# A change to a kernel

A Trainium2 kernel in raw Bass. Each change is traced through the code before it is run; then its result is given, and at the end why.

## The inputs

From the reference program:

~~~python
kernel_name = 'mk_xattn_seq_d4_seqx_r8_741e6a'
~~~

The reference program's inputs, by name, type and shape:

~~~text
x: float32 [8, 256, 256]
ctx_1024: float32 [8, 1601, 128]
pos_1xS: int32 [1, 256]
mask_BxS2_bk0: bool [8, 1601]
mask_BxS_ik0: int32 [8, 256]
L0_xattn_ln_q_g: float32 [256]
L0_xattn_ln_q_b: float32 [256]
L0_xattn_Wq: float32 [256, 1024]
L0_xattn_Wkv: float32 [128, 2048]
L0_xattn_Wo: float32 [1024, 256]
L0_xattn_attn_gate: float32 [1]
L0_xattn_ln_ff_g: float32 [256]
L0_xattn_ln_ff_b: float32 [256]
L0_xattn_W1: float32 [256, 1024]
L0_xattn_W2: float32 [1024, 256]
L0_xattn_ff_gate: float32 [1]
L1_xattn_ln_in_w: float32 [256]
L1_xattn_ln_post_attn_w: float32 [256]
L1_xattn_ln_post_cross_w: float32 [256]
L1_xattn_v_qkv: float32 [256, 768]
L1_xattn_l_qkv: float32 [256, 768]
L1_xattn_v_dense: float32 [256, 256]
L1_xattn_l_dense: float32 [256, 256]
L1_xattn_cq_w: float32 [256, 128]
L1_xattn_ckv_w: float32 [128, 256]
L1_xattn_cdense_w: float32 [128, 256]
L1_xattn_v_gate: float32 [256, 688]
L1_xattn_v_up: float32 [256, 688]
L1_xattn_v_down: float32 [688, 256]
L1_xattn_l_gate: float32 [256, 688]
L1_xattn_l_up: float32 [256, 688]
L1_xattn_l_down: float32 [688, 256]
L2_xattn_W_mem: float32 [256, 128]
L2_xattn_W_gate: float32 [256, 512]
L2_xattn_b_gate: float32 [256]
L2_xattn_norm_w: float32 [256]
L3_xattn_ln_q_g: float32 [256]
L3_xattn_ln_q_b: float32 [256]
L3_xattn_Wq: float32 [256, 1024]
L3_xattn_Wkv: float32 [128, 2048]
L3_xattn_Wo: float32 [1024, 256]
L3_xattn_attn_gate: float32 [1]
L3_xattn_ln_ff_g: float32 [256]
L3_xattn_ln_ff_b: float32 [256]
L3_xattn_W1: float32 [256, 1024]
L3_xattn_W2: float32 [1024, 256]
L3_xattn_ff_gate: float32 [1]
~~~

## The kernel

This version passes the check below. Parts that the changes do not touch are left out, as marked.

~~~python
# ... lines 1 to 3 stand in the diff
ALU = mybir.AluOpType
ACT = mybir.ActivationFunctionType
AX_X = mybir.AxisListType.X
AXES_XY = mybir.AxisListType.XY
F32 = mybir.dt.float32
I32 = mybir.dt.int32
U8 = mybir.dt.uint8
F32R = mybir.dt.float32r
P = 128
B = 8
Q = 256
D = 256
C = 128
S = 1601
NT = B * Q // P
KT = (S + P - 1) // P
SP = KT * P
# ... lines 21 to 25 left out
CHUNK = (S + 7) // 8 * 2
S_EVEN = 4 * CHUNK
SCORE_CHUNKS = [(c, min(BANK, S - c)) for c in range(0, S, BANK)]
EVEN_CHUNKS = [(c, CHUNK) for c in range(0, S_EVEN, CHUNK)]
TURN_GROUPS = [range(k, min(k + 4, KT)) for k in range(0, KT, 4)]
def by_bank(ps):
    return ps[:, :].rearrange("p (c k) -> p c k", k=BANK)[:, :, 0:CHUNK]
def by_chunk(sb):
    return sb[:, :].rearrange("p (c k) -> p c k", k=CHUNK)
# ... lines 35 to 44 left out
    def sb(self, name, shape, dt=F32):
        return self.ctx.enter_context(self.nc.sbuf_tensor(f"{self.name}_{name}", shape, dt))
    def ps(self, name, shape, dt=F32):
        return self.ctx.enter_context(self.nc.psum_tensor(f"{self.name}_{name}", shape, dt))
    def sem(self, name):
        self.sems.append(self.nc.alloc_semaphore(f"{self.name}_{name}"))
        return self.sems[-1]
    def block(self):
        return self.ctx.enter_context(self.nc.Block())
def load_phase(nc, st, io):
    with Phase(nc, "load") as ph:
# ... lines 56 to 70 left out
def tile_statistics(dve, st, j):
    return dve.bn_stats(st.stats[:, bass.ds(j, 1), :].squeeze(1), st.X[:, bass.ds(j, 1), :].squeeze(1))
def row_statistics(dve, chain, stats, rows, eps, rms, root_asked, root_taken):
    even, odd = stats[:, :, 1], stats[:, :, 4]
    chain(dve.tensor_tensor(rows[:, 2, :], even, odd, ALU.add))
    chain(dve.tensor_tensor(rows[:, 3, :], even, odd, ALU.subtract))
# ... lines 77 to 88 left out
class Chain:
    def __init__(self, eng, sem):
        self.eng, self.sem, self.count = eng, sem, 0
    def __call__(self, instruction):
        instruction.then_inc(self.sem, 1)
        self.count += 1
        self.wait()
    def add(self, n):
        self.count += n
    def wait(self):
        self.eng.wait_ge(self.sem, self.count)
class GatedWeights:
    def __init__(self, ph, st, io, name, heads, width, scale, gate):
        self.st, self.io, self.name, self.scale, self.gate = st, io, name, scale, gate
        self.wq = ph.sb("wq", [width, heads, D])
        self.wk = ph.sb("wk", [width, heads, C])
# ... lines 105 to 112 left out
    def load(self, sp):
        st, io, name = self.st, self.io, self.name
        sp.dma_start(self.wq[:, :, :], io[f"{name}_wq"]).then_inc(self.loaded, 16)
        sp.dma_start(self.wk[:, :, :], io[f"{name}_wk"]).then_inc(self.loaded, 16)
        sp.dma_start(self.g[:, 0:1], io[self.gate].to_broadcast([P, 1])).then_inc(self.wo_loaded, 16)
        sp.dma_start(st.Wo[:, :], io[f"{name}_wo"].rearrange("p t d -> p (t d)")).then_inc(self.wo_loaded, 16)
        sp.dma_start(st.Wv[:, :], io[f"{name}_wv"]).then_inc(self.wo_loaded, 16)
        sp.wait_ge(self.wo_loaded, 48)
    def tensor(self, pe):
        pe.wait_ge(self.loaded, 32)
        for n, (h0, f) in enumerate(self.groups):
            if n >= 4:
                pe.wait_ge(self.copied, n - 3)
            for i in range(4):
                ins = pe.matmul(self.prod[n % 4][:, i * C:(i + 1) * C], self.wq[:, h0 + i, f * P:(f + 1) * P],
                                self.wk[:, h0 + i, :], start=True, stop=True)
            ins.then_inc(self.made, 1)
    def scalar(self, act):
        for n, (h, f) in enumerate(self.groups):
            act.wait_ge(self.made, n + 1)
            act.activation(self.st.A[:, f, h * C:(h + 4) * C], self.prod[n % 4][:, :], ACT.Copy,
# ... lines 134 to 141 left out
class SplitWeights:
    def __init__(self, ph, st, io, make_pieces):
        self.io, self.pieces = io, make_pieces(ph, st)
        self.loaded = [ph.sem(f"piece{i}_loaded") for i in range(len(self.pieces))]
        self.hi_ready = ph.sem("hi_ready")
    def load(self, sp):
        for loaded, (inputs, staging, hi, lo) in zip(self.loaded, self.pieces):
            at = 0
            for name in inputs:
                source = self.io[name]
                source = source.rearrange("p a c -> p (a c)")
                sp.dma_start(staging[:, at:at + source.shape[1]], source).then_inc(loaded, 16)
                at += source.shape[1]
    def tensor(self, pe):
        pass
    def scalar(self, act):
        for loaded, (inputs, staging, hi, lo) in zip(self.loaded, self.pieces):
            act.wait_ge(loaded, 16 * len(inputs))
            act.activation(hi, staging, ACT.Copy).then_inc(self.hi_ready, 1)
    def gpsimd(self, pool):
        for i, (inputs, staging, hi, lo) in enumerate(self.pieces):
# ... lines 163 to 166 left out
def norm_phase(nc, st, io, name, kind, gain=None, shift=None, eps=0.0, beside=None, fresh=False):
    with Phase(nc, name) as ph:
# ... lines 169 to 233 left out
        def _(act):
# ... lines 235 to 244 left out
            with act.Fori(0, NT // 2) as i:
                for par in range(2):
                    j = 2 * i + par
                    act.wait_ge(turn_done, j + 3)
                    for f in range(2):
                        to = st.XT[:, f, bass.ts(j, P)]
                        src = turned[par][:, f * P:(f + 1) * P]
                        if kind == "ln":
                            ins = act.activation(to, src, ACT.Identity, scale=gs[:, 0, f:f + 1],
                                                 bias=gs[:, 1, f:f + 1])
# ... lines 255 to 259 left out
def memory_attention_phase(nc, st, io):
    with Phase(nc, "memory") as ph:
        ctxT = [ph.sb(f"ctxT{i}", [P, S_EVEN]) for i in range(2)]
# ... lines 263 to 276 left out
        ctx_loaded = [ph.sem(f"ctx_loaded{i}") for i in range(2)]
# ... lines 278 to 280 left out
        scored = ph.sem("scored")
# ... lines 282 to 303 left out
        def _(sp):
            def load(b, par):
                sp.dma_start(ctxT[par][:, :], io["ctxT"][bass.ds(b, 1), :, :].rearrange("a c s -> (a c) s")).then_inc(ctx_loaded[par], 16)
                sp.dma_start(ctx[par][:, :, :], io["ctx"][bass.ds(b, 1), :, :, :].rearrange("a p k c -> (a p) k c")).then_inc(ctx_loaded[par], 16)
# ... lines 308 to 318 left out
        def _(pe):
            pe.sem_inc(turned, 2 * NG)
            def scores(b, par, qt):
                pe.wait_ge(g_copied, b + 2)
                pe.wait_ge(maxed, 2 * b + qt + 1)
                for c, w in SCORE_CHUNKS:
                    ins = pe.matmul(ps_s[:, c:c + w], g_sb[par][:, qt * P:(qt + 1) * P], ctxT[par][:, c:c + w],
                                    start=True, stop=True)
                ins.then_inc(scored, 1)
            def make_g(b):
                pe.wait_ge(g_copied, b + 1)
                for f in range(2):
                    ins = pe.matmul(ps_g, st.A[:, f, 0:C], st.XT[:, f, bass.ts(b, Q)], start=(f == 0), stop=(f == 1))
# ... lines 332 to 354 left out
            def first():
                make_g(0)
                pe.wait_ge(ctx_loaded[0], 32)
                scores(0, 0, 0)
                make_g(1)
                scores(0, 0, 1)
                turn(0, 0, range(NG))
            def step(b, par, half, at_end):
                pe.wait_ge(ctx_loaded[par], 32 * (half + 1))
                scores(b, par, 0)
# ... lines 365 to 371 left out
                scores(b, par, 1)
                output(b - 1)
                turn(b, 0, range(NG))
            def last():
# ... lines 376 to 378 left out
            drive(pe, first, step, last)
        @block.vector
        def _(dve):
# ... lines 382 to 384 left out
            def rowmax(b, qt):
                dve.wait_ge(scored, 2 * b + qt + 1)
# ... lines 387 to 397 left out
            def finish(b, par):
# ... lines 399 to 403 left out
                for qt in range(2):
                    ins = dve.tensor_scalar(st.MC[:, bass.ds(2 * b + qt, 1), :].squeeze(1), ps_o[:, qt, :], inv[:, qt:qt + 1], None, ALU.mult)
# ... lines 406 to 417 left out
            def last():
                copy_turned(B - 1, 1, 1)
                finish(B - 1, 1)
            drive(dve, first, step, last)
        @block.scalar
        def _(act):
            act.sem_inc(g_copied, 1)
            act.sem_inc(turn_act, 1)
            def copy_g(b, par):
                act.wait_ge(g_made, b + 1)
                act.activation(g_sb[par][:, :], ps_g, ACT.Copy).then_inc(g_copied, 1)
            def exponential(b, par, qt):
                act.wait_ge(maxed, 2 * b + qt + 2)
                act.activation(probs[qt][:, :], probs[qt][:, :], ACT.Exp, scale=-1.0, bias=negmax[:, qt:qt + 1],
                               accum_out=rowsum[:, par, qt:qt + 1]).then_inc(exped, 1)
            def copy_turned(b, qt, par):
                for g in (0, 2):
                    tiles = TURN_GROUPS[g]
                    act.wait_ge(turned, NG * (2 * b + qt + 2) + g + 1)
                    act.activation(pT[par][:, tiles[0]:tiles[-1] + 1, qt * P:(qt + 1) * P],
                                   ps_t[0][:, :].rearrange("p (k q) -> p k q", q=P), ACT.Copy).then_inc(turn_act, 1)
            def copy_u(b):
                act.wait_ge(pv_done, b + 1)
                act.activation(u_sb[:, :], ps_u, ACT.Copy).then_inc(u_copied, 1)
# ... lines 442 to 455 left out
            def last():
                copy_turned(B - 1, 1, 1)
                copy_u(B - 1)
            drive(act, first, step, last)
def grouped_attention_phase(nc, st, io, name, heads, width):
    HG = P // width
    NJ = heads // HG
    J_ALL = B * NJ
    W = HG * Q
# ... lines 465 to 467 left out
    assert HG == 2 and NJ == 8 and V_PARTS == 7 and (NJ * KT) % 4 == 0
    FILLS_IN_LOOP = [{2: (0, 0), 5: (0, 1), 8: (0, 2)}, {8: (0, 6)}, {8: (1, 3)}, {}, {8: (2, 3)}, {}, {8: (3, 3)}, {}]
    FILLS_BEHIND = [[(0, 3), (0, 4), (0, 5)]] + [[(1 + j // 2, f) for f in ((4, 5, 6) if j % 2 else (0, 1, 2))]
                                                 for j in range(NJ - 2)] + [[]]
# ... lines 472 to 484 stand in the diff
        x_lo = ph.sb("x_lo", [P, 2, Q], F32R)
        a_hi = ph.sb("a_hi", [P, 2, HG * C], F32R)
        a_lo = ph.sb("a_lo", [P, 2, HG * C], F32R)
        wv_hi = [ph.sb(f"wv_hi{i}", [P, 2 * P], F32R) for i in range(2)]
        wv_lo = [ph.sb(f"wv_lo{i}", [P, 2 * P], F32R) for i in range(2)]
        g_hi = ph.sb("g_hi", [P, W], F32R)
        g_lo = ph.sb("g_lo", [P, W], F32R)
# ... lines 492 to 497 left out
        u_sb = ph.sb("u_sb", [P, Q])
        ps_s = [ph.ps(f"ps_s{i}", [P, BANK]) for i in range(4)]
        ps_x = ph.ps("ps_x", [P, BANK])
# ... lines 501 to 510 stand in the diff
        a_ready = ph.sem("a_ready")
        wv_ready = ph.sem("wv_ready")
        ctx_hi_ready = ph.sem("ctx_hi_ready")
        ctx_ready = ph.sem("ctx_ready")
# ... lines 515 to 517 left out
        scored = ph.sem("scored")
        taken = ph.sem("taken")
# ... lines 520 to 526 left out
        v_made = ph.sem("v_made")
# ... lines 528 to 534 left out
        dve_passed = ph.sem("dve_passed")
        act_passed = ph.sem("act_passed")
        pool_passed = ph.sem("pool_passed")
        block = ph.block()
# ... lines 539 to 544 stand in the diff
            for b in range(1, B - 1):
                for j in range(NJ):
                    slot(b, j, False, False)
            for j in range(NJ):
# ... lines 549 to 576 stand in the diff
                pool.wait_ge(exped, NG * J + 1)
                pool.sem_inc(pool_passed, 1)
                if not (first and j < 2):
                    pool.wait_ge(sums_made, J - 1)
                pool.tensor_tensor(both, p[:, 0:0 + 2, :], p[:, 2:2 + 2, :], ALU.add).then_inc(added_up, 1)
                for n, k in enumerate(range(4, 12, 2)):
                    pool.wait_ge(added_up, ADDS * J + n + 1)
                    pool.sem_inc(pool_passed, 1)
# ... lines 585 to 587 left out
                pool.sem_inc(pool_passed, 1)
                pool.tensor_tensor(one, one, other, ALU.add).then_inc(added_up, 1)
                pool.wait_ge(added_up, ADDS * J + 6)
                pool.sem_inc(pool_passed, 1)
# ... lines 592 to 623 stand in the diff
                    if j == 0:
                        pe.wait_ge(x_ready, b + 1)
                for i in heads_of:
                    steps = [(a, x, f) for a, x in ((a_hi, x_hi), (a_hi, x_lo), (a_lo, x_hi)) for f in range(2)]
                    for n, (a, x, f) in enumerate(steps):
                        ins = pe.matmul(ps_m[:, i * Q:(i + 1) * Q], a[:, f, i * C:(i + 1) * C], x[:, f, :],
                                        start=(n == 0), stop=(n == len(steps) - 1))
                if heads_of[-1] == HG - 1:
                    ins.then_inc(g_made, 1)
            def make_v(b, fill):
                i, part = fill
                n = FILLS * b + FILL_ORDER.index(fill)
                if part == 0:
                    pe.wait_ge(wv_ready, NJ // 2 * b + i + 1)
                pe.wait_ge(v_taken, n)
                for k in range(2 * part, min(2 * part + 2, KT)):
# ... lines 640 to 648 stand in the diff
                for k in PV_RUNS[run]:
                    w = min(P, S - k * P)
                    for i in range(HG):
                        head = j % 2 * P + i * width
# ... lines 653 to 666 left out
            def take_sums(J, j):
                pe.wait_ge(added_up, ADDS * (J + 1))
                for i in range(HG):
# ... lines 670 to 678 left out
            def slot(b, j, first, last):
                J = NJ * b + j
                started = not (first and j == 0)
                finishing = not (first and j < 2)
                ending = last and j == NJ - 1
# ... lines 684 to 694 stand in the diff
                        make_v(b, fills_in_loop[k])
                fills = list(FILLS_BEHIND[j])
                if started:
                    pe.wait_ge(exped, NG * J)
                    pe.wait_ge(v_taken, FILLS * b + V_PARTS * ((j - 1) // 2 + 1))
# ... lines 700 to 712 left out
                if not ending:
                    if finishing and not ahead:
                        pe.wait_ge(x_added, J - 1)
                    make_g(b + (j + 1) // NJ, J + 1, (j + 1) % NJ, [i for i in range(HG) if i not in ahead])
# ... lines 717 to 740 left out
        def _(dve):
            def running_max(J, j, k):
                tile = probs[j % 2][:, k, :]
                dve.wait_ge(taken, KT * J + k + 1)
# ... lines 745 to 753 left out
            def shift(J, j, n):
                tiles = GROUPS[n]
                s = probs[j % 2][:, (tiles[0]):(tiles[-1]) + 1, :]
                count = len(tiles)
                if n == 0:
                    dve.wait_ge(m_ready, J + 1)
                dve.tensor_tensor(s, s, ps_x[:, :].unsqueeze(1).to_broadcast([P, count, W]), ALU.subtract).then_inc(shifted, 1)
# ... lines 761 to 771 stand in the diff
            def normalise(J):
                dve.wait_ge(inverted, J + 1)
                dve.tensor_tensor(u_sb[:, :], ps_u[:, 0:Q], inv_rows[:, :], ALU.mult).then_inc(u_ready, 1)
            def add(J, b):
                dve.wait_ge(out_made, J + 1)
                x = st.X[:, bass.ds(2 * b, 2), :]
# ... lines 778 to 783 left out
            def slot(b, j, first, last):
                J = NJ * b + j
                started = not (first and j == 0)
                finishing = not (first and j < 2)
                ending = last and j == NJ - 1
                for k in range(KT):
                    running_max(J, j, k)
# ... lines 791 to 799 stand in the diff
                shift(J, j, 1)
                shift(J, j, 2)
                if started:
                    invert(J - 1)
# ... lines 804 to 809 left out
            dve.tensor_scalar(bias[:, :].rearrange("p (b k) -> p b k", k=KT),
                              mask_in[:, :].bitcast(U8).rearrange("p (b k) -> p b k", k=16)[:, :, 0:KT],
                              MASKED, -MASKED, ALU.mult, ALU.add).then_inc(bias_made, 1)
            dve.wait_ge(bias_made, 1)
# ... lines 814 to 824 stand in the diff
            add(J - 2, B - 1)
            invert(J - 1)
            normalise(J - 1)
            add(J - 1, B - 1)
            take_statistics(J - 1, B - 1)
        @block.scalar
        def _(act):
# ... lines 832 to 838 stand in the diff
                act.activation(s, s, ACT.Exp).then_inc(exped, 1)
            def take_v(b, fill):
                i, part = fill
                tiles = min(2, KT - 2 * part)
                w = min(P, S - 2 * part * P)
                act.wait_ge(v_made, FILLS * b + FILL_ORDER.index(fill) + 1)
                act.activation(v_sb[i % 2][0:w, 2 * part:2 * part + tiles, :],
                               ps_v[0:w, 0:2 * P * tiles].rearrange("p (k c) -> p k c", c=2 * P),
                               ACT.Copy).then_inc(v_taken, 1)
# ... lines 848 to 856 stand in the diff
                ending = last and j == NJ - 1
                fills_in_loop = FILLS_IN_LOOP[j]
# ... lines 859 to 875 stand in the diff
                    g_high(J + 1)
                if FILLS_BEHIND[j]:
# ... lines 878 to 885 stand in the diff
    NP = heads // 2
    NJ = heads // HG
    P_ALL, J_ALL = B * NP, B * NJ
    PAD = P // HG
    VW = width + 1
    SCALE = width ** -0.5
    W = CHUNK
    ROWS = 80
    M0 = 96
    assert PAD == 4 * width and NP == 8 and len(EVEN_CHUNKS) == 4 and KT == 13 and len(TURN_GROUPS) == 4
    PIECES = [range(0, 4), range(4, 7), range(7, 10), range(10, KT)]
    PIECE_AT = [{2: 2, 6: 3}, {6: 0, 11: 1}]
# ... lines 898 to 900 left out
    with Phase(nc, name) as ph:
        flat_a = st.A[:, :, :].rearrange("p a c -> p (a c)")
        k_hi = flat_a[:, 0:S_EVEN].bitcast(F32R)
        k_lo = flat_a[:, S_EVEN:2 * S_EVEN].bitcast(F32R)
        ctx = st.Bw[:, 0:S_EVEN]
        v_cols = heads * VW + PAD - VW + 1
        v_sb = st.Bw[:, S_EVEN:S_EVEN + KT * v_cols].rearrange("p (k c) -> p k c", c=v_cols)
# ... lines 908 to 913 left out
        sums_of = ph.sb("sums_of", [P, HG])
# ... lines 915 to 918 left out
        kx = [ph.sb(f"kx{i}", [P, S_EVEN], F32R) for i in range(4)]
# ... lines 920 to 923 left out
        inv = ph.sb("inv", [P, 2, HG])
        inv_wide = ph.sb("inv_wide", [P, 2, HG, PAD])
# ... lines 926 to 931 left out
        ctx_loaded = ph.sem("ctx_loaded")
# ... lines 933 to 942 left out
        v_made = ph.sem("v_made")
        v_taken = ph.sem("v_taken")
        scored = ph.sem("scored")
# ... lines 946 to 961 left out
        act_passed = ph.sem("act_passed")
        pool_passed = ph.sem("pool_passed")
# ... lines 964 to 975 left out
        def _(sp):
            def load_context(b):
                sp.dma_start(ctx, io["ctxT"][bass.ds(b, 1), :, :].rearrange("a c s -> (a c) s")).then_inc(ctx_loaded, 16)
            def spread(p):
                src = slice(2 * width * p, 2 * width * (p + 1))
                for k_part, q_part, at in ((k_hi, q_hi, 0), (k_hi, q_lo, 16), (k_lo, q_hi, 32), (k_lo, q_lo, 64)):
                    rows = slice(at, at + 2 * width)
                    sp.dma_start(kx[p % 4][rows, :].bitcast(F32), k_part[src, :].bitcast(F32)).then_inc(k_spread[p % 4], 16)
                    sp.dma_start(q_mixed[p % 2][rows, :].bitcast(F32), q_part[src, :].bitcast(F32)).then_inc(q_spread[p % 2], 16)
            def slot(b, p, first, last):
                n = NP * b + p
                if p == 2 and not last:
                    sp.wait_ge(v_made, 4 * b + 4)
                    sp.sem_inc(sp_passed, 1)
                    load_context(b + 1)
                if last and p >= 4:
# ... lines 992 to 1019 left out
        def _(pool):
            def pick(b, p):
                n = NP * b + p
                pool.wait_ge(q_spread[p % 2], 64 * (NP // 2 * b + p // 2 + 1))
                pool.sem_inc(pool_passed, 1)
# ... lines 1025 to 1027 left out
            def slot(b, p, first, last):
                if last and p >= 4:
                    return
                pool.wait_ge(st_made, KT * (NP * b + p + 1))
                pool.sem_inc(pool_passed, 1)
# ... lines 1033 to 1048 left out
        def _(pe):
# ... lines 1050 to 1056 left out
            def make_v(g):
# ... lines 1058 to 1061 left out
                ins.then_inc(v_made, 1)
            def half_scores(n, p, hh):
# ... lines 1064 to 1068 left out
                ins.then_inc(scored, 1)
# ... lines 1070 to 1105 left out
            def slot(b, p, first, last):
# ... lines 1107 to 1115 left out
                for k in range(KT):
# ... lines 1117 to 1134 left out
                    if k in PIECE_AT[par] and (par or before):
                        piece = PIECE_AT[par][k]
                        if par:
                            pe.wait_ge(exped, KT * n + PIECES[piece][-1] + 1)
# ... lines 1139 to 1150 left out
                    if p < 2 and k in V_AT[p]:
                        if p == 0 and k == 8:
                            pe.wait_ge(m_ready, n + 2)
                            pe.wait_ge(ctx_loaded, 16 * b + 16)
# ... lines 1155 to 1160 left out
                    if making and (p, k) in K_AT:
                        i = K_AT[p, k]
                        if i == 0:
                            pe.wait_ge(ctx_loaded, 16 * b + 32)
# ... lines 1165 to 1182 left out
            pe.wait_ge(ctx_loaded, 16)
# ... lines 1184 to 1201 left out
        def _(dve):
            def half_max(n, p, hh):
                t, half = hh // 2, hh % 2
                dve.wait_ge(scored, 8 * n + hh + 1)
# ... lines 1206 to 1217 left out
            def q_low(b):
                dve.wait_ge(q_hi_ready, b + 1)
                dve.tensor_tensor(q_lo[:, :], ps_m[:, 0:Q], q_hi[:, :].bitcast(F32), ALU.subtract).then_inc(q_ready, 1)
            def k_low(b, i):
                c, w = EVEN_CHUNKS[i]
                dve.wait_ge(k_hi_ready, 4 * b + i + 1)
                dve.tensor_tensor(k_lo[:, c:c + w], ps_m[:, 0:w], k_hi[:, c:c + w].bitcast(F32), ALU.subtract).then_inc(k_ready, 1)
            def invert(J):
                dve.wait_ge(sums_made, J + 1)
                dve.reciprocal(inv[:, :, :].rearrange("p t i -> p (t i)"), ps_u[:, Q:Q + 2 * HG]).then_inc(inverse_made, 1)
                dve.wait_ge(inverse_made, J + 1)
                dve.tensor_copy(inv_wide[:, :, :, :].rearrange("p t i c -> p (t i) c"),
                                inv[:, :, :].rearrange("p t i -> p (t i)").unsqueeze(2).to_broadcast([P, 2 * HG, PAD])).then_inc(inverted, 1)
# ... lines 1231 to 1290 left out
        def _(act):
            def q_high(b):
                act.wait_ge(q_made, b + 1)
                act.activation(q_hi[:, :], ps_m[:, 0:Q], ACT.Copy).then_inc(q_hi_ready, 1)
            def k_high(b, i):
                c, w = EVEN_CHUNKS[i]
                act.wait_ge(k_made, 4 * b + i + 1)
                act.activation(k_hi[:, c:c + w], ps_m[:, 0:w], ACT.Copy).then_inc(k_hi_ready, 1)
            def take_v(b, g):
                tiles = TURN_GROUPS[g]
                w = min(P, S - tiles[0] * P)
                act.wait_ge(v_made, 4 * b + g + 1)
                act.activation(v_sb[0:w, tiles[0]:tiles[-1] + 1, 0:heads * VW].rearrange("p k (h n) -> p k h n", n=VW)[:, :, :, 0:width],
                               ps_m[0:w, 0:P * len(tiles)].rearrange("p (k h n) -> p k h n", h=heads, n=width),
                               ACT.Copy).then_inc(v_taken, 1)
            def exponential(n, p, k):
                w = min(P, S - k * P)
                act.wait_ge(st_made, KT * n + k + 1)
                act.sem_inc(act_passed, 1)
                act.activation(probsT[p % 2][0:w, k, :], ps_st[(KT * p + k) % 2][0:w, :], ACT.Exp, scale=SCALE).then_inc(exped, 1)
            def take_u(J):
                act.wait_ge(pv_done, 4 * J + 4)
                act.activation(u_raw[:, :], ps_u[:, 0:Q], ACT.Copy).then_inc(u_raw_ready, 1)
            def slot(b, p, first, last):
# ... lines 1315 to 1318 left out
                for k in range(KT):
                    if not par and before:
                        if k == 0:
                            act.wait_ge(pv_done, 4 * J - 2)
                            act.sem_inc(act_passed, 1)
                        if k == 7:
                            act.wait_ge(pv_done, 4 * J - 1)
                            act.sem_inc(act_passed, 1)
                        if k == 10:
                            act.wait_ge(pv_done, 4 * J)
                            act.sem_inc(act_passed, 1)
                    if par and before and k == 0:
                        act.wait_ge(pv_done, 4 * J)
                        act.sem_inc(act_passed, 1)
# ... lines 1333 to 1339 left out
                    if making and p == 4:
                        if k == 6:
                            act.wait_ge(k_spread[3], 64 * (NP // 4 * b + 2))
                            act.sem_inc(act_passed, 1)
                            act.wait_ge(q_spread[1], 64 * (NP // 2 * b + 4))
                            act.sem_inc(act_passed, 1)
# ... lines 1346 to 1357 left out
def mlp_phase(nc, st, io, name, gate):
    F = 4 * D
    FT = F // P
    TC = BANK
    NC = B * Q // TC
    (w1_hi, w1_lo), (w2_hi, w2_lo) = st.mlp_weights
    with Phase(nc, name) as ph:
        g = ph.sb("g", [P, 2])
        x_hi = [ph.sb(f"x_hi{i}", [P, 2, TC], F32R) for i in range(2)]
        x_lo = [ph.sb(f"x_lo{i}", [P, 2, TC], F32R) for i in range(2)]
# ... lines 1368 to 1375 left out
        x_ready = ph.sem("x_ready")
# ... lines 1377 to 1382 left out
        pool_passed = ph.sem("pool_passed")
# ... lines 1384 to 1391 left out
        def _(pool):
            with pool.Fori(0, NC // 2) as i:
                for par in range(2):
                    c = 2 * i + par
                    src = st.XT[:, :, bass.ts(c, TC)]
                    pool.wait_ge(gelu_done, FT * (2 * i) + 2)
                    pool.sem_inc(pool_passed, 1)
                    pool.tensor_copy(x_hi[par][:, :, :], src).then_inc(x_hi_ready, 1)
                    pool.wait_ge(x_hi_ready, c + 1)
                    pool.sem_inc(pool_passed, 1)
                    pool.tensor_tensor(x_lo[par][:, :, :], src, x_hi[par][:, :, :].bitcast(F32), ALU.subtract).then_inc(x_ready, 1)
        @block.tensor
        def _(pe):
# ... lines 1405 to 1408 left out
            with pe.Fori(0, NC // 2) as i:
                for par in range(2):
                    c = 2 * i + par
                    pe.wait_ge(x_ready, c + 1)
# ... lines 1413 to 1443 left out
        def _(dve):
# ... lines 1445 to 1447 left out
            with dve.Fori(0, NC // 2) as i:
                for par in range(2):
                    for t in range(FT):
# ... lines 1451 to 1454 left out
                        dve.tensor_tensor(hid_lo[par][:, t, :], hid[t % 2][:, :], hid_hi[par][:, t, :].bitcast(F32),
                                          ALU.subtract).then_inc(hid_ready, 1)
# ... lines 1457 to 1510 left out
def self_attention_phase(nc, st, io):
    H, W = 16, 16
    with Phase(nc, "self") as ph:
# ... lines 1514 to 1539 left out
        v_made = ph.sem("v_made")
# ... lines 1541 to 1546 left out
        scored = ph.sem("scored")
# ... lines 1548 to 1559 left out
        pool_passed = ph.sem("pool_passed")
# ... lines 1561 to 1568 left out
        def _(pe):
# ... lines 1570 to 1578 left out
            def project_v(b):
# ... lines 1580 to 1584 left out
                ins.then_inc(v_made, 1)
# ... lines 1586 to 1591 left out
            def batch(b, at_end):
                n0 = b * H
                for h in range(H + 2):
                    if h < H:
# ... lines 1596 to 1603 left out
                        pe.matmul(s[:, P:3 * P], qm[:, h, P:2 * P], kT[:, f, :], start=True, stop=True)\
                            .then_inc(scored, 1)
# ... lines 1606 to 1659 left out
        def _(dve):
# ... lines 1661 to 1663 left out
            def pick(to, src, b, sem, seen):
# ... lines 1665 to 1668 left out
                dve.tensor_tensor(to[:, 1, :, :], src, to[:, 0, :, :], ALU.subtract).then_inc(sem, 1)
# ... lines 1670 to 1693 left out
            def batch(b, at_end, at_start=False):
                n0 = b * H
                k0 = 7 + 8 * b
                for h in range(H):
# ... lines 1698 to 1700 left out
                    dve.wait_ge(scored, n + 1)
# ... lines 1702 to 1712 left out
                    if h == 5 and not at_end:
                        dve.wait_ge(v_made, b + 1)
# ... lines 1715 to 1739 left out
        def _(act):
            act.sem_inc(exped, 4)
            act.sem_inc(pT_ready, 2)
            def copy_projections(b):
                act.wait_ge(v_made, b + 1)
                act.activation(v_sb[:, :, :], ps_v[:, :, :], ACT.Copy).then_inc(v_ready, 1)
                for t in range(2):
# ... lines 1747 to 1749 left out
                    act.activation(kT[:, :, t * P:(t + 1) * P],
                                   ps_t[t][:, 2 * P:4 * P].rearrange("p (f q) -> p f q", f=2),
                                   ACT.Copy).then_inc(qkT_ready, 1)
            def batch(b, at_end):
                n0 = b * H
                for h in range(H + 1):
                    if h < H:
                        n = n0 + h
                        p = h % 2
                        for t in range(2):
# ... lines 1760 to 1762 left out
                            act.activation(probs[:, p, cols], neg[:, p, cols], ACT.Exp, scale=-1.0,
                                           bias=negmax[:, p, t:t + 1],
                                           accum_out=rowsum[:, t, h:h + 1]).then_inc(exped, 1)
                    if h >= 1:
# ... lines 1767 to 1770 left out
                        act.activation(pT[:, p, :], ps_t[p][:, 0:3 * P], ACT.Copy).then_inc(pT_ready, 1)
# ... lines 1772 to 1778 left out
        def _(pool):
            with pool.Fori(0, B) as b:
                pool.wait_ge(qkT_ready, 2 * b + 2)
                pool.sem_inc(pool_passed, 1)
# ... lines 1783 to 1785 left out
def expert_mlp_phase(nc, st, io):
    FT = (EXPERT_F + P - 1) // P
    TC = Q
# ... lines 1789 to 1791 left out
    with Phase(nc, "experts") as ph:
        lm = ph.sb("lm", [P, B * Q])
        x_hi = ph.sb("x_hi", [P, 2, TC], F32R)
        x_lo = ph.sb("x_lo", [P, 2, TC], F32R)
# ... lines 1796 to 1815 left out
        pool_passed = ph.sem("pool_passed")
# ... lines 1817 to 1825 left out
        def _(pool):
            def chunk(c, par, first):
                src = st.XT[:, :, bass.ts(c, TC)]
                if not first:
                    pool.wait_ge(z_ready, 8 * c)
                pool.sem_inc(pool_passed, 1)
                pool.tensor_copy(x_hi[:, :, :], src).then_inc(x_split, 1)
                pool.wait_ge(x_split, 2 * c + 1)
                pool.sem_inc(pool_passed, 1)
                pool.tensor_tensor(x_lo[:, :, :], src, x_hi[:, :, :].bitcast(F32), ALU.subtract).then_inc(x_split, 1)
# ... lines 1836 to 1838 left out
                pool.sem_inc(pool_passed, 1)
# ... lines 1840 to 1895 left out
        def _(dve):
            def chunk(c, par, first):
                tokens = bass.ts(c, TC)
                for t in range(FT):
# ... lines 1900 to 1908 left out
                    dve.tensor_tensor(h_lo[i][:, :], hid[i][:, :], h_hi[i][:, :].bitcast(F32), ALU.subtract).then_inc(steps, 1)
# ... lines 1910 to 1936 left out
def gate_phase(nc, st, io):
    with Phase(nc, "gate") as ph:
        wg = ph.sb("wg", [P, 4, D])
        bias = ph.sb("bias", [P, D])
# ... lines 1941 to 1954 left out
        pool_passed = ph.sem("pool_passed")
# ... lines 1956 to 1965 left out
        def _(sp):
            sp.dma_start(wg[:, :, :], io["L2_gateT"]).then_inc(loaded, 16)
            sp.dma_start(bias[:, :], io["L2_gate_b"].to_broadcast([P, D])).then_inc(loaded, 16)
            sp.dma_start(norm_w[:, :], io["L2_norm_w"].to_broadcast([P, D])).then_inc(loaded, 16)
        @block.gpsimd
        def _(pool):
            pool.wait_ge(loaded, 48)
            with pool.Fori(0, NT // 2) as i:
                for par in range(2):
                    j = 2 * i + par
                    pool.wait_ge(turned, j + 1)
                    pool.sem_inc(pool_passed, 1)
                    pool.tensor_copy(mc[par][:, :], st.MC[:, bass.ds(j, 1), :].squeeze(1)).then_inc(mc_ready, 1)
                    pool.wait_ge(z_made, j + 1)
                    pool.sem_inc(pool_passed, 1)
                    pool.tensor_copy(zT[par][:, 0:2, :], st.XT[:, :, bass.ts(j, P)]).then_inc(hs_ready, 1)
# ... lines 1982 to 2004 left out
        def _(act):
            act.sem_inc(zT_ready, 2)
            with act.Fori(0, NT // 2) as i:
                for par in range(2):
# ... lines 2009 to 2011 left out
                    act.activation(zT[par][:, 2:4, :], ps_t[par][:, 0:2 * P].rearrange("p (f q) -> p f q", f=2),
                                   ACT.Copy).then_inc(zT_ready, 1)
# ... lines 2014 to 2020 left out
        def _(dve):
# ... lines 2022 to 2024 left out
            with dve.Fori(0, NT // 2) as i:
                for par in range(2):
                    dve.wait_ge(fused, 2 * i + par + 1)
                    dve.wait_ge(z_made, 2 * i + par + 3)
                    dve.tensor_tensor(g[par][:, :], ps_z[par][:, :], bias[:, :], ALU.add).then_inc(summed, 1)
                for par in range(2):
# ... lines 2031 to 2035 left out
                    dve.tensor_tensor(st.X[:, bass.ds(j, 1), :].squeeze(1), g[par][:, :],
                                      st.X[:, bass.ds(j, 1), :].squeeze(1), ALU.add).then_inc(fused, 1)
# ... lines 2038 to 2052 left out
        def sb(name, shape):
            return ctx.enter_context(nc.sbuf_tensor(name, shape, F32))
        st.vm = sb("vm", [P, B, Q])
        st.rope = sb("rope", [P, 2, 24])
        st.head_rows = sb("head_rows", [P, 8])
# ... lines 2058 to 2063 left out
        st.expert_weights = [[ctx.enter_context(nc.sbuf_tensor(f"{n}_{part}", shape, F32R)) for part in ("hi", "lo")]
                             for n, shape in shapes.items()]
# ... lines 2066 to 2077 left out
        st.mlp_weights = [[ctx.enter_context(nc.sbuf_tensor(f"{n}_{w}_{part}", shape, F32R)) for part in ("hi", "lo")]
                          for w, shape in shapes.items()]
# ... lines 2080 to 2090 left out
        def sb(name, shape):
            return ctx.enter_context(nc.sbuf_tensor(name, shape, F32))
        st = State()
        st.ident = sb("ident", [P, P])
        st.X = sb("X", [P, NT, D])
        st.stats = sb("stats", [P, NT, 6])
        st.XT = sb("XT", [P, 2, B * Q])
        st.A = sb("A", [P, 2, 16 * C])
        st.Bw = sb("Bw", [P, 16 * D])
        st.Wv, st.Wo = st.Bw[:, 0:8 * P], st.Bw[:, 8 * P:8 * P + 8 * D]
# ... lines 2101 to 2125 left out
def layout(inputs):
# ... lines 2127 to 2133 left out
    def halves(v):
# ... lines 2135 to 2208 left out
    io = {k: nc.dram_tensor(f"in_{k}", v.shape, mybir.dt.from_np(v.dtype), kind="ExternalInput").ap()
          for k, v in arrays.items()}
# ... lines 2211 to 2214 left out
~~~

## The check

Each version is built for the chip and then run in the instruction-level simulator with its race detector on. The run must end, and the outputs must be finite and agree with the reference within bounds. A version can fail by a data race, a semaphore race, a deadlock, NaN or inf, wrong values, a read of memory that it has not written, or a refusal by the build. The simulator fills memory that was never written with NaN and refuses most reads of bytes that still belong to an earlier tile.

## Change 1, to the kernel above

~~~diff
--- before.py
+++ after.py
@@ -1,3 +1,4 @@
+import itertools
 from contextlib import ExitStack
 import concourse.bass as bass
 from concourse import mybir
@@ -472,13 +473,12 @@
     FILL_ORDER = [f for j in range(NJ) for f in list(FILLS_IN_LOOP[j].values()) + FILLS_BEHIND[j]]
     assert FILL_ORDER == [(i, f) for i in range(NJ // 2) for f in range(V_PARTS)]
     with Phase(nc, name) as ph:
-        ctx_in = ph.sb("ctx_in", [P, S_EVEN])
-        ctx_hi = ph.sb("ctx_hi", [P, KT * P], F32R)
-        ctx_lo = ph.sb("ctx_lo", [P, KT * P], F32R)
+        ctx_in = [ph.sb(f"ctx_in{i}", [P, CHUNK]) for i in range(2)]
+        ctx_hi = [ph.sb(f"ctx_hi{i}", [P, KT * P], F32R) for i in range(2)]
+        ctx_lo = [ph.sb(f"ctx_lo{i}", [P, KT * P], F32R) for i in range(2)]
         mask_in = ph.sb("mask_in", [P, B * 4], I32)
         pads = ph.sb("pads", [P, KT])
         bias = ph.sb("bias", [P, B * KT])
-        bias_now = ph.sb("bias_now", [P, KT])
         ones = ph.sb("ones", [P, width])
         ident_r = ph.sb("ident_r", [P, P], F32R)
         x_hi = ph.sb("x_hi", [P, 2, Q], F32R)
@@ -501,10 +501,9 @@
         ps_v = ph.ps("ps_v", [P, BANK])
         ps_u = ph.ps("ps_u", [P, BANK])
         ps_m = ph.ps("ps_m", [P, BANK])
-        ctx_loaded = ph.sem("ctx_loaded")
+        ctx_loaded = [ph.sem(f"ctx_loaded{i}") for i in range(2)]
         masks_loaded = ph.sem("masks_loaded")
         bias_made = ph.sem("bias_made")
-        bias_ready = ph.sem("bias_ready")
         consts_ready = ph.sem("consts_ready")
         halves = ph.sem("halves")
         x_ready = ph.sem("x_ready")
@@ -539,6 +538,16 @@
         NG = len(GROUPS)
         FILLS = NJ // 2 * V_PARTS
         ADDS = 7
+        PIECES = len(EVEN_CHUNKS)
+        PIECE_IN = {2: 0, 3: 1, 4: 2, 5: 3}
+        def raw(b, piece):
+            return ctx_in[piece % 2][:, :]
+        def hi_part(b, piece):
+            c, w = EVEN_CHUNKS[piece]
+            return ctx_hi[b % 2][:, c:c + w]
+        def lo_part(b, piece):
+            c, w = EVEN_CHUNKS[piece]
+            return ctx_lo[b % 2][:, c:c + w]
         def drive(eng, slot):
             for j in range(NJ):
                 slot(0, j, True, False)
@@ -549,28 +558,39 @@
                 slot(B - 1, j, False, True)
         @block.sync
         def _(sp):
-            def load(b):
-                sp.dma_start(ctx_in[:, :], io["ctxT"][bass.ds(b, 1), :, :].rearrange("a c s -> (a c) s")).then_inc(ctx_loaded, 16)
-            load(0)
+            def load(b, piece):
+                c, w = EVEN_CHUNKS[piece]
+                sp.dma_start(raw(b, piece), io["ctxT"][b:b + 1, :, c:c + w].rearrange("a c s -> (a c) s")).then_inc(ctx_loaded[piece % 2], 16)
+            load(0, 0)
+            load(0, 1)
             sp.dma_start(mask_in[:, :], io["mask"]).then_inc(masks_loaded, 16)
             sp.dma_start(pads[:, :], io["pads"]).then_inc(masks_loaded, 16)
-            for b in range(1, B):
-                sp.wait_ge(ctx_ready, b)
-                load(b)
+            for n in range(2, PIECES * B):
+                sp.wait_ge(ctx_ready, n - 1)
+                load(n // PIECES, n % PIECES)
         @block.gpsimd
         def _(pool):
-            SPLITS = 1 + NJ + NJ // 2
-            def split(hi, lo, src, ready, done):
+            splits = itertools.count(1)
+            def split(hi, lo, src, ready):
                 pool.tensor_copy(hi, src).then_inc(halves, 1)
-                pool.wait_ge(halves, done)
+                pool.wait_ge(halves, next(splits))
                 pool.sem_inc(pool_passed, 1)
                 pool.tensor_tensor(lo, src, hi.bitcast(F32), ALU.subtract).then_inc(ready, 1)
-            def split_x(b, done):
-                split(x_hi[:, :, :], x_lo[:, :, :], st.XT[:, :, bass.ts(b, Q)], x_ready, done)
-            def split_a(j, done):
-                split(a_hi[:, :, :], a_lo[:, :, :], st.A[:, :, j * HG * C:(j + 1) * HG * C], a_ready, done)
-            def split_wv(i, done):
-                split(wv_hi[i % 2][:, :], wv_lo[i % 2][:, :], st.Wv[:, 2 * i * P:(2 * i + 2) * P], wv_ready, done)
+            def split_x(b):
+                split(x_hi[:, :, :], x_lo[:, :, :], st.XT[:, :, bass.ts(b, Q)], x_ready)
+            def split_a(j):
+                split(a_hi[:, :, :], a_lo[:, :, :], st.A[:, :, j * HG * C:(j + 1) * HG * C], a_ready)
+            def split_wv(i):
+                split(wv_hi[i % 2][:, :], wv_lo[i % 2][:, :], st.Wv[:, 2 * i * P:(2 * i + 2) * P], wv_ready)
+            def split_context(b, piece):
+                if piece == 0 and b > 1:
+                    pool.wait_ge(scored, KT * NJ * (b - 1))
+                    pool.sem_inc(pool_passed, 1)
+                    pool.wait_ge(v_made, FILLS * (b - 1))
+                    pool.sem_inc(pool_passed, 1)
+                pool.wait_ge(ctx_loaded[piece % 2], 16 * ((PIECES * b + piece) // 2 + 1))
+                pool.sem_inc(pool_passed, 1)
+                split(hi_part(b, piece), lo_part(b, piece), raw(b, piece), ctx_ready)
             def add_up(J, j, first):
                 p = probs[j % 2]
                 both, one, other = sums[j % 2][:, :, :], sums[j % 2][:, 0, :], sums[j % 2][:, 1, :]
@@ -592,32 +612,32 @@
                 pool.tensor_tensor(one, one, p[:, KT - 1, :], ALU.add).then_inc(added_up, 1)
             def slot(b, j, first, last):
                 J = NJ * b + j
-                done = SPLITS * b + 5 + j + (j + 1) // 2 + (j == NJ - 1)
                 if not (last and j == NJ - 1):
                     pool.wait_ge(g_made, J + 2)
                     pool.sem_inc(pool_passed, 1)
                 if j == NJ - 2 and not last:
-                    split_x(b + 1, done)
-                    done = done + 1
+                    split_x(b + 1)
                 if not (last and j >= NJ - 2):
-                    split_a((j + 2) % NJ, done)
+                    split_a((j + 2) % NJ)
                 if j % 2 == 0 and not (last and j == NJ - 2):
-                    split_wv((j // 2 + 1) % (NJ // 2), done + 1)
+                    split_wv((j // 2 + 1) % (NJ // 2))
+                if j in PIECE_IN and not last:
+                    split_context(b + 1, PIECE_IN[j])
                 add_up(J, j, first)
-            split_x(0, 1)
-            split_a(0, 2)
-            split_wv(0, 3)
+            split_x(0)
+            split_a(0)
+            split_wv(0)
             pool.wait_ge(g_made, 1)
-            split_a(1, 4)
+            split_a(1)
             drive(pool, slot)
         @block.tensor
         def _(pe):
-            def scores(j, k):
+            def scores(b, j, k):
                 keys = slice(k * P, (k + 1) * P)
                 out = ps_s[(KT * j + k) % 4][:, :]
-                pe.matmul(out, ctx_hi[:, keys], g_hi[:, :], start=True, stop=False)
-                pe.matmul(out, ctx_hi[:, keys], g_lo[:, :], start=False, stop=False)
-                pe.matmul(out, ctx_lo[:, keys], g_hi[:, :], start=False, stop=True).then_inc(scored, 1)
+                pe.matmul(out, ctx_hi[b % 2][:, keys], g_hi[:, :], start=True, stop=False)
+                pe.matmul(out, ctx_hi[b % 2][:, keys], g_lo[:, :], start=False, stop=False)
+                pe.matmul(out, ctx_lo[b % 2][:, keys], g_hi[:, :], start=False, stop=True).then_inc(scored, 1)
             def make_g(b, J, j, heads_of):
                 if heads_of[0] == 0:
                     pe.wait_ge(a_ready, J + 1)
@@ -640,9 +660,9 @@
                     w = min(P, S - k * P)
                     out = ps_v[0:w, (k % 2) * 2 * P:(k % 2 + 1) * 2 * P]
                     c = slice(k * P, k * P + w)
-                    pe.matmul(out, ctx_hi[:, c], wv_hi[i % 2][:, :], start=True, stop=False)
-                    pe.matmul(out, ctx_hi[:, c], wv_lo[i % 2][:, :], start=False, stop=False)
-                    ins = pe.matmul(out, ctx_lo[:, c], wv_hi[i % 2][:, :], start=False, stop=True)
+                    pe.matmul(out, ctx_hi[b % 2][:, c], wv_hi[i % 2][:, :], start=True, stop=False)
+                    pe.matmul(out, ctx_hi[b % 2][:, c], wv_lo[i % 2][:, :], start=False, stop=False)
+                    ins = pe.matmul(out, ctx_lo[b % 2][:, c], wv_hi[i % 2][:, :], start=False, stop=True)
                 ins.then_inc(v_made, 1)
             def pv(j, run):
                 v = v_sb[j // 2 % 2]
@@ -684,11 +704,11 @@
                 fills_in_loop = FILLS_IN_LOOP[j]
                 pe.wait_ge(g_ready, J + 1)
                 if j == 0:
-                    pe.wait_ge(ctx_ready, b + 1)
+                    pe.wait_ge(ctx_ready, PIECES * (b + 1))
                 for k in range(KT):
                     if k % 2 == 0 and (started or k > 2):
                         pe.wait_ge(taken, KT * J + (k - 2 if k < KT - 1 else k - 3))
-                    scores(j, k)
+                    scores(b, j, k)
                     if k == 4 and finishing:
                         output(J - 2, (j - 2) % NJ)
                     if k in fills_in_loop:
@@ -761,11 +781,9 @@
             def g_low(J):
                 dve.wait_ge(g_hi_ready, J + 1)
                 dve.tensor_tensor(g_lo[:, :], ps_m[:, :], g_hi[:, :].bitcast(F32), ALU.subtract).then_inc(g_ready, 1)
-            def context_low(b):
-                dve.wait_ge(ctx_hi_ready, b + 1)
-                dve.tensor_tensor(ctx_lo[:, 0:S_EVEN], ctx_in[:, :], ctx_hi[:, 0:S_EVEN].bitcast(F32), ALU.subtract).then_inc(ctx_ready, 1)
-            def place_bias(b):
-                dve.tensor_copy(bias_now[:, :], bias[:, bass.ds(KT * b, KT)]).then_inc(bias_ready, 1)
+            def first_context_low(piece):
+                dve.wait_ge(ctx_hi_ready, piece + 1)
+                dve.tensor_tensor(lo_part(0, piece), raw(0, piece), hi_part(0, piece).bitcast(F32), ALU.subtract).then_inc(ctx_ready, 1)
             def invert(J):
                 dve.wait_ge(sums_made, J + 1)
                 dve.reciprocal(inv_rows[:, :], ps_m[:, 0:Q]).then_inc(inverted, 1)
@@ -791,9 +809,6 @@
                 if finishing:
                     add(J - 2, b if j >= 2 else b - 1)
                 highest(J)
-                if j == NJ - 1 and not last:
-                    context_low(b + 1)
-                    place_bias(b + 1)
                 shift(J, j, 0)
                 if not ending:
                     g_low(J + 1)
@@ -814,11 +829,11 @@
             dve.tensor_tensor(bias[:, :].rearrange("p (b k) -> p b k", k=KT),
                               bias[:, :].rearrange("p (b k) -> p b k", k=KT),
                               pads[:, :].unsqueeze(1).to_broadcast([P, B, KT]), ALU.add).then_inc(bias_made, 1)
-            dve.memset(ctx_hi[:, S_EVEN:].bitcast(F32), 0.0)
-            dve.memset(ctx_lo[:, S_EVEN:].bitcast(F32), 0.0)
-            dve.wait_ge(bias_made, 2)
-            place_bias(0)
-            context_low(0)
+            for i in range(2):
+                dve.memset(ctx_hi[i][:, S_EVEN:].bitcast(F32), 0.0)
+                dve.memset(ctx_lo[i][:, S_EVEN:].bitcast(F32), 0.0)
+            for piece in range(PIECES):
+                first_context_low(piece)
             g_low(0)
             drive(dve, slot)
             J = J_ALL
@@ -832,7 +847,7 @@
             def take_scores(b, J, j, k):
                 act.wait_ge(scored, KT * J + k + 1)
                 act.activation(probs[j % 2][:, k, :], ps_s[(KT * j + k) % 4][:, :], ACT.Identity,
-                               bias=bias_now[:, k:k + 1]).then_inc(taken, 1)
+                               bias=bias[:, KT * b + k:KT * b + k + 1]).then_inc(taken, 1)
             def exponential(J, j, n):
                 s = probs[j % 2][:, (GROUPS[n][0]):(GROUPS[n][-1]) + 1, :]
                 act.wait_ge(shifted, NG * J + n + 1)
@@ -848,9 +863,9 @@
             def g_high(J):
                 act.wait_ge(g_made, J + 1)
                 act.activation(g_hi[:, :], ps_m[:, :], ACT.Copy).then_inc(g_hi_ready, 1)
-            def context_high(b):
-                act.wait_ge(ctx_loaded, 16 * b + 16)
-                act.activation(ctx_hi[:, 0:S_EVEN], ctx_in[:, :], ACT.Copy).then_inc(ctx_hi_ready, 1)
+            def first_context_high(piece):
+                act.wait_ge(ctx_loaded[piece % 2], 16 * (piece // 2 + 1))
+                act.activation(hi_part(0, piece), raw(0, piece), ACT.Copy).then_inc(ctx_hi_ready, 1)
             def slot(b, j, first, last):
                 J = NJ * b + j
                 finishing = not (first and j < 2)
@@ -859,17 +874,12 @@
                 if finishing:
                     act.wait_ge(added_up, ADDS * (J - 1))
                     act.sem_inc(act_passed, 1)
-                if j == 0:
-                    act.wait_ge(bias_ready, b + 1)
-                    act.sem_inc(act_passed, 1)
                 for k in range(KT):
                     take_scores(b, J, j, k)
                     if k == 2 and j > 0 and FILLS_BEHIND[j - 1]:
                         take_v(b, FILLS_BEHIND[j - 1][2])
                     if k in fills_in_loop:
                         take_v(b, fills_in_loop[k])
-                if j == NJ - 1 and not last:
-                    context_high(b + 1)
                 if FILLS_BEHIND[j]:
                     take_v(b, FILLS_BEHIND[j][0])
                 if not ending:
@@ -878,8 +888,11 @@
                     take_v(b, FILLS_BEHIND[j][1])
                 for n in range(NG):
                     exponential(J, j, n)
-            context_high(0)
+            for piece in range(PIECES):
+                first_context_high(piece)
             g_high(0)
+            act.wait_ge(bias_made, 2)
+            act.sem_inc(act_passed, 1)
             drive(act, slot)
 def narrow_attention_phase(nc, st, io, name, heads, width):
     HG = 4
~~~

### Trace

1. Hunks in order.
 - Import of `itertools`.
 - Buffers: `ctx_in` becomes two [P, 402] tiles. `ctx_hi` and `ctx_lo` become pairs of [P, 1664]. `bias_now` goes.
 - Semaphores: `ctx_loaded` becomes a pair and `bias_ready` goes.
 - Helpers `raw`, `hi_part`, `lo_part`, with `PIECES` = 4 and `PIECE_IN` {2:0, 3:1, 4:2, 5:3}.
 - Sync: 32 piece loads, gated by `ctx_ready`.
 - GpSimd: counter `splits` for `halves`; new `split_context`, called at j = 2..5.
 - Tensor: `scores` and `make_v` index `b % 2`; the wait becomes `PIECES * (b + 1)`.
 - Vector: `context_low` and `place_bias` go; `first_context_low` serves batch 0 only; two pairs of memsets; the wait on `bias_made` goes.
 - Scalar: reads `bias` directly; `first_context_high` for batch 0; a wait on `bias_made` 2 before the slots.

2. Sizes. CHUNK = (1608 // 8) * 2 = 402, and S_EVEN = 1608. The context buffers were 6432 + 2·6656 = 19744 bytes per partition, plus 52 for `bias_now`. They are now 2·1608 + 4·6656 = 29840, a growth of 10044.
 Do they fit? From the uses, `probs` takes 53248, `v_sb` 26624, `sums` 8192, and the split operands and other shown tiles about 20 KiB. The shown persistent tiles take about 65 KiB. That is near 204000 of the roughly 208 KiB (212992) that the Trainium skill's SBUF page gives as usable. Lines 492 to 497 are left out, so the total cannot be formed. Room stays an open risk; nothing printed shows an overflow.

3. Sync loads, first trips. `load(0, 0)` goes to buffer 0 and `load(0, 1)` to buffer 1. n = 2 waits for `ctx_ready` 1 and overwrites buffer 0; n = 3 waits for 2; n = 4 waits for 3; n = 31 waits for 30.
 Can load n overwrite a piece still being read? `ctx_ready` = n-1 means pieces 0..n-2 have their low parts, and piece n-2 is the last user of that buffer. For batch 0 its ScalarE read came earlier, through `ctx_hi_ready`. For later batches the GpSimd copy came earlier, through `halves`. The reuse is ordered.

4. Can two DMAs fill one semaphore together? The DMA page warns that in-flight transfers sharing a semaphore mix their engine increments. On `ctx_loaded[0]`, load 2 is issued only after piece 0 was consumed, hence after its full 16 arrived. One transfer per semaphore is in flight, so each threshold has one meaning.
 Thresholds: batch 0 piece 2 waits for 32 on index 0. Batch 1 piece 0 waits for 16·(4//2+1) = 48, which loads 0, 2 and 4 supply. Batch 1 piece 1 waits for 48 on index 1 (loads 1, 3, 5). Batch 7 piece 3 waits for 16·(31//2+1) = 256, sixteen loads. All agree.

5. DRAM slice. `io["ctxT"][b:b + 1, :, c:c + w]` has c up to 1206 and ends at 1608, the width the old whole load used. Dimension a has size 1, so it merges with c, and `raw` is [P, 402]. Shapes match.

6. Startup. ScalarE does pieces 0 to 3: piece 2 needs load 2, load 2 needs `ctx_ready` 1, and that comes from VectorE's piece 0, which needs `ctx_hi_ready` 1. ScalarE has already issued that one before it blocks on piece 2. The masks are queued before SP's first wait, so VectorE's bias work is not behind a piece. No cycle.

7. `ctx_ready` now has two incrementing engines. Could a GpSimd increment stand in for a VectorE one? GpSimd's first `split_context` runs in slot (0, 2) after `pool.wait_ge(g_made, J + 2)` = 4. TensorE makes that g in its slot 2, after `pe.wait_ge(ctx_ready, PIECES * (b + 1))` = 4 in slot 0. VectorE's four increments therefore precede the fifth, causally, and SP's waits at 1 to 4 belong to VectorE alone.

8. Reuse of `ctx_hi[b % 2]`. Target batch 2 writes buffer 0 in slot (1, 2), behind `scored` ≥ 13·8·1 = 104 and `v_made` ≥ 28. Batch 0 emits 104 `scored` increments and 4·7 = 28 `v_made`, all in its own slots (`FILL_ORDER` is asserted). Each increment sits on the last matmul of its group, and the TensorE page says matmuls complete in program order. Batch 7 waits for 624 and 168, which are batches 0..5, and batch 5 is the last user of buffer 1. TensorE meanwhile reads the other buffer. Target batch 1 skips the waits, and buffer 1 has no earlier reader.

9. Does TensorE see whole data? For batch 1 it waits for 8, meaning all four low parts, each after its high part through `halves`. Columns 1608 to 1664 of both buffers come from `dve.memset`, which precedes VectorE's `ctx_ready` increments. The VectorE queue is strict FIFO, and the memsets touch no columns that the pieces write. The low part of piece 3 ends at 1608, so no column is left unwritten.

10. `halves` counting. `next(splits)` is evaluated as each copy is emitted, in a statically unrolled program, so every wait equals the number of copies issued. Old closed forms 1, 2, 3, 4 match the first four. GpSimd's low-part read of `hi` waits on its own copy. Its operands are in SBUF only, and the F32R output form is already used by `split_x`.

11. Could the new GpSimd waits deadlock? Slot (b, j) does `split_a`, `split_wv`, then `split_context`, then `add_up`. `split_context` needs a DMA that depends only on earlier pieces, plus TensorE work of batch b-1, already behind `g_made`. In slot (0, 3), piece 1 needs load 5, which needs `ctx_ready` 4. In slot (0, 4), piece 2 needs load 6, which needs 5, given by piece 0 in slot (0, 2). Everything points backwards. TensorE's wait at (b+1, 0) needs GpSimd slot (b, 5), whose own needs come from earlier slots. In the last batch `not last` stops the splits; total increments are 4 + 7·4 = 32, and SP needs 30.

12. Bias. ScalarE now reads `bias[:, KT * b + k : ... + 1]` with Python integers, up to column 103 of 104, a [P, 1] pointer. `act.wait_ge(bias_made, 2)` precedes `drive`, and the second increment is on the final add. VectorE's removed wait guarded only `place_bias`, which has gone. No later write touches `bias` in the printed lines. The removed `act_passed` increments have no printed waiter.

13. Removed `context_high` and `context_low`: `ctx_hi_ready` remains used for 1..4 only. No printed caller of `scores` keeps the old signature, and the printed `make_v` reads `b % 2`.

14. Weighing. The riskiest new access is GpSimd's overwrite of `ctx_hi[b % 2]`, closed by `pool.wait_ge(scored, KT * NJ * (b - 1))` and the matching `v_made` wait. The remaining doubt is SBUF space, which the printed lines cannot settle. The forecast is that the version passes.

Verdict before the run: it passes the check (chance of passing: 84 in 100).

### Result

The version passed the check. It also gave the right result on a Trainium2 chip.

## Why change 1 passed

A near version failed with a semaphore race:

~~~text
SemaphoreRace: Activation (I-15386) waits for semaphore $100 L0_attn_ctx_loaded >= 16, which can be met by SP (I-345) (incremented it to 16) and also by SP (I-346) (incremented it to 32): on hardware the wait may pass after either.
~~~

From that version to this one:

~~~diff
--- before.py
+++ after.py
@@ -502,5 +502,5 @@
         ps_u = ph.ps("ps_u", [P, BANK])
         ps_m = ph.ps("ps_m", [P, BANK])
-        ctx_loaded = ph.sem("ctx_loaded")
+        ctx_loaded = [ph.sem(f"ctx_loaded{i}") for i in range(2)]
         masks_loaded = ph.sem("masks_loaded")
         bias_made = ph.sem("bias_made")
@@ -561,5 +561,5 @@
             def load(b, piece):
                 c, w = EVEN_CHUNKS[piece]
-                sp.dma_start(raw(b, piece), io["ctxT"][b:b + 1, :, c:c + w].rearrange("a c s -> (a c) s")).then_inc(ctx_loaded, 16)
+                sp.dma_start(raw(b, piece), io["ctxT"][b:b + 1, :, c:c + w].rearrange("a c s -> (a c) s")).then_inc(ctx_loaded[piece % 2], 16)
             load(0, 0)
             load(0, 1)
@@ -589,5 +589,5 @@
                     pool.wait_ge(v_made, FILLS * (b - 1))
                     pool.sem_inc(pool_passed, 1)
-                pool.wait_ge(ctx_loaded, 16 * (PIECES * b + piece + 1))
+                pool.wait_ge(ctx_loaded[piece % 2], 16 * ((PIECES * b + piece) // 2 + 1))
                 pool.sem_inc(pool_passed, 1)
                 split(hi_part(b, piece), lo_part(b, piece), raw(b, piece), ctx_ready)
@@ -865,5 +865,5 @@
                 act.activation(g_hi[:, :], ps_m[:, :], ACT.Copy).then_inc(g_hi_ready, 1)
             def first_context_high(piece):
-                act.wait_ge(ctx_loaded, 16 * (piece + 1))
+                act.wait_ge(ctx_loaded[piece % 2], 16 * (piece // 2 + 1))
                 act.activation(hi_part(0, piece), raw(0, piece), ACT.Copy).then_inc(ctx_hi_ready, 1)
             def slot(b, j, first, last):
~~~

The easiest place to break is the double-buffered load. SP issues `load(0, 0)` and `load(0, 1)` back to back, with no wait between them. In the near version both incremented one `ctx_loaded`. The message says Activation's wait for >= 16 can be met by I-345 (to 16) and also by I-346 (to 32); these are likely the two loads, and the waiter likely `first_context_high(0)`. The wait could then pass with piece 0 unlanded.

Here `.then_inc(ctx_loaded[piece % 2], 16)` gives each buffer its own semaphore. The next load on that semaphore is issued only after `sp.wait_ge(ctx_ready, n - 1)`, that is, after the buffer's previous piece has been consumed. One transfer per semaphore is in flight, and the thresholds `16 * (piece // 2 + 1)` and `16 * ((PIECES * b + piece) // 2 + 1)` count only that buffer's loads: 48 for batch 1 piece 0, 256 for batch 7 piece 3.

The deciding rule is in the message and on the Trainium skill's DMA page: two DMAs in flight on one semaphore mix their completions, so a wait that counts only one of them needs that one on a semaphore of its own. The older kernel used one semaphore safely because `sp.wait_ge(ctx_ready, b)` kept a single context load in flight.

The split buffers are reused safely through the `scored` and `v_made` waits in `split_context`.

The trace in hindsight. Step 4 decided it: it asked whether two DMAs can fill one semaphore together and closed that with the per-buffer semaphores and the `ctx_ready` gate, which is the near version's fault. Step 8 closed the other large risk, the overwrite of `ctx_hi[b % 2]`; 104, 28, 624 and 168 recount correctly. Step 2 left SBUF room open because lines 492 to 497 are left out; the build's acceptance settles that it fits. The chip run gave the right result as well.

To carry over. When one DMA load is split into pieces that are prefetched into two buffers, check that no wait counts only one of two transfers in flight that increment the same semaphore, and recount each wait's threshold per buffer.
